# A change to a kernel

A Trainium2 kernel in raw Bass. Each change is traced through the code before it is run; then its result is given, and at the end why.

## The inputs

From the reference program:

~~~python
kernel_name = 'mk_seq_postln_d1_jaxref_r4_234f24'
~~~

The reference program's inputs, by name, type and shape:

~~~text
L0_attn_x: float32 [8, 512, 256]
L0_attn_Wq: float32 [256, 256]
L0_attn_Wk: float32 [256, 256]
L0_attn_Wv: float32 [256, 512]
L0_attn_Wg: float32 [256, 512]
L0_attn_Wo: float32 [512, 256]
L0_attn_gn_weight: float32 [128]
L0_ffn_w_gate: int32 [768, 256]
L0_ffn_w_up: int32 [768, 256]
L0_ffn_w_down: int32 [256, 768]
~~~

## The kernel

This version passes the check below. Parts that the changes do not touch are left out, as marked.

~~~python
from contextlib import ExitStack
import numpy as np
import concourse.bass as bass
from concourse import mybir
F32 = mybir.dt.float32
F32R = mybir.dt.float32r
I32 = mybir.dt.int32
ALU = mybir.AluOpType
ACT = mybir.ActivationFunctionType
P = 128
D = 256
KD = D // P
# ... lines 13 to 20 left out
TS = SEQ // P
# ... lines 22 to 24 left out
X1T_LAG, DOWN_LAG = 3, 6
# ... lines 26 to 29 left out
PACKED = NATURAL + 1
# ... lines 31 to 52 left out
def build_block(nc, xT, x, w_proj, w_o, gn, w_ffn, rope, rope_by_row, out, k_rows, x1_rows):
    tokens = x.shape[0]
    NT = tokens // P
    NSEQ = NT // TS
    LAST = NT + DOWN_LAG + 2
    with ExitStack() as ctx:
# ... lines 59 to 165 left out
        qk_done, v_done, g_done = sem("qk_done"), sem("v_done"), sem("g_done")
# ... lines 167 to 173 left out
        v_copied, g_gated = sem("v_copied"), sem("g_gated")
        scores_done, masked = sem("scores_done"), sem("masked")
        o_done, state_done = sem("o_done"), sem("state_done")
        state_half, state_kept = sem("state_half"), sem("state_kept")
        update_done, mid_kept, next_kept, recalled = sem("update_done"), sem("mid_kept"), sem("next_kept"), sem("recalled")
        squared, ms_ready, rms_ready, y_ready = sem("squared"), sem("ms_ready"), sem("rms_ready"), sem("y_ready")
        yT_done, yT_high, yT_split = sem("yT_done"), sem("yT_high"), sem("yT_split")
        wo_done, z1_ready, z1_stats, z1_moments = sem("wo_done"), sem("z1_ready"), sem("z1_stats"), sem("z1_moments")
# ... lines 182 to 188 left out
        down_done, z2_ready, z2_stats, z2_moments = sem("down_done"), sem("z2_ready"), sem("z2_stats"), sem("z2_moments")
# ... lines 190 to 195 left out
        def at(n, lag):
            s = n + lag
            return s, s // TS, s % TS
# ... lines 199 to 269 left out
        def qk_bank(s, t):
            if s >= PACKED:
                return packed_rows(s, 1)
            return row_bank(t, 0 if natural(s) else 2)
        def v_bank(s, t):
            if s >= PACKED:
                return packed_rows(s, 3)
            if not natural(s):
                return row_bank(t, 0)
            return b_ffn[1] if is_slot(s, 0) else row_bank(t, 1 if without_down(s) else 2)
        def g_bank(s, t):
            if s >= PACKED:
                return packed_rows(s, 4)
            return b_ffn[0] if is_slot(s, 0) else row_bank(t, 3)
        def wo_bank(s, t):
            n = s - 2
            if n + 3 >= NT:
                return b_rows[LAST_ROWS["out", n]]
            return packed_rows(n + 3, 2) if n + 3 > PACKED else row_bank(t, 4)
        def down_bank(s, t):
            n = s - DOWN_LAG
            if n + 7 >= NT:
                return b_rows[LAST_ROWS["down", n]]
            return packed_rows(n + 7, 0) if n + 7 >= PACKED else row_bank(t + 1, 1)
        def x1_bank(s, t):
            return b_head[0] if isinstance(s, int) and s >= NT else b_ffn[(3 * t) % 2]
        def back(q, t, lag):
# ... lines 297 to 305 stand in the diff
            (NT + 3, 0): 1, (NT + 3, 2): 0}
        block = ctx.enter_context(nc.Block())
        @block.sync
        def _(sp):
            def load_xT(pair, ring):
                sp.dma_start(xT_raw[:, ring], xT[bass.ds(pair * P, P), :].rearrange("p (k n) -> p k n", k=KD)).then_inc(xT_in[ring], 16)
            def load_x(pair, ring):
                rows = x[bass.ds(pair * 2 * P, 2 * P), :].rearrange("(a p) d -> p a d", p=P)
                sp.dma_start(x_sb[:, 2 * ring:2 * ring + 2, :], rows).then_inc(x_in[ring], 16)
            def load_w_proj(c):
                for k in range(KD):
                    sp.dma_start(wp_raw[:, c, k], w_proj[c, k]).then_inc(wp_in[KD * c + k], 16)
            load_xT(0, 0)
            load_w_proj(0)
            load_w_proj(1)
            load_w_proj(2)
            sp.dma_start(rope_sb[:, 0], rope[0]).then_inc(rope_in[0], 16)
            sp.dma_start(rope_sb[:, 1], rope[1]).then_inc(rope_in[1], 16)
            load_xT(1, 1)
            sp.dma_start(wo_raw[:], w_o).then_inc(wo_in, 16)
            sp.dma_start(gn_sb[:], gn).then_inc(gn_in, 16)
            load_x(0, 0)
            sp.wait_ge(wp_split, 3 * KD)
            for c in range(NFP):
                if c == 1:
                    sp.wait_ge(xT_split, 2)
                    load_xT(2, 0)
# ... lines 333 to 339 left out
            def slot(s, q, t):
# ... lines 341 to 349 left out
                if t % 2 == 0 and exists(m) and (not isinstance(s, int) or m + 4 < NT):
                    qm, tm = back(q, t, 3)
                    sp.wait_ge(z1_ready, m + 1)
# ... lines 353 to 364 left out
            def move_k(n):
                sp.wait_ge(scores_done, n)
# ... lines 367 to 399 left out
        def _(pe):
# ... lines 401 to 409 left out
            row_stages = [(0, v_copied), (DOWN_LAG + 1, z2_ready), (0, rot_parts), (0, g_gated), (2, z1_ready)]
            first_row_stages = [row_stages[2], row_stages[1], row_stages[0], *row_stages[3:]]
            turn_stages = [(2, yT_split), (0, qkT_kept)]
            def split_product(dst, stat, mov, begun=False, more=False, last_waits=None):
                n = len(stat)
                for i in range(n):
# ... lines 416 to 418 left out
                    for j, (a, b) in enumerate(passes):
                        if last_waits and i == n - 1 and j == len(passes) - 1:
                            last_waits()
                        mm = pe.matmul(dst, a, b, start=(i == 0 and j == 0 and not begun),
                                       stop=(i == n - 1 and j == len(passes) - 1 and not more),
                                   skip_group_check=begun or more)
# ... lines 425 to 448 left out
            def project(s, q, t, c, done):
# ... lines 450 to 460 left out
                elif without_down(s):
                    if c == 0 and s > 1:
                        pe.wait_ge(g_gated, s)
                    if c == 1 and exists(s - 3):
                        pe.wait_ge(z1_ready, s - 2)
                    elif c == 1:
                        pe.wait_ge(rot_parts, s)
                    if c == 2:
                        pe.wait_ge(v_copied, s + 1)
# ... lines 470 to 473 left out
                elif s == PACKED:
                    pe.wait_ge(z2_ready, s - 6)
                elif s > PACKED:
                    pe.wait_ge(z1_ready, s - 2)
# ... lines 478 to 492 left out
                elif is_slot(s, 1) and c == 1:
                    split_product(dst[:], stat[:1], mov[:1], more=True)
                    turn_qk(0, 0, 0)
                    mm = split_product(dst[:], stat[1:], mov[1:], begun=True)
# ... lines 497 to 506 left out
            def keys_and_queries(s, q, t, last_waits=None):
# ... lines 508 to 511 left out
                if s > PACKED:
                    pe.wait_ge(g_gated, s)
                elif s == PACKED:
                    pe.wait_ge(z1_ready, s - 2)
# ... lines 516 to 528 left out
            def free_heads(s, q, t):
# ... lines 530 to 544 left out
                if tn < TS - 1:
                    pe.wait_ge(v_copied, n + 1)
# ... lines 547 to 550 left out
            def recall_and_score(s, q, t):
# ... lines 552 to 556 left out
                if exists(n):
# ... lines 558 to 569 left out
                    mm.then_inc(scores_done, 1)
            def turn_x1(s, q, t):
                n, tn = s - X1T_LAG, back(q, t, X1T_LAG)[1]
# ... lines 573 to 588 left out
            def retain(s, q, t):
# ... lines 590 to 593 left out
                pe.wait_ge(v_copied, n + 1)
# ... lines 595 to 616 left out
            def turn_y(s, q, t):
                n = s - 2
                if exists(n):
                    pe.wait_ge(y_ready, n + 1)
                    if n + 3 > PACKED:
                        if n + 3 == PACKED + 1 or n + 3 >= NT:
                            pe.wait_ge(qkT_kept, turned_before(n + 3) + (1 if n + 3 >= NT else 0))
                        pe.wait_ge(yT_split, n)
                    else:
                        wait_bank(s, 0, turn_stages)
                    if is_slot(s, NATURAL):
                        pe.wait_ge(q_first_copied, 1)
                    for h in range(H):
                        dst = b_turn[:, h * P:(h + 1) * P]
                        if chunked(n) and h % 2:
                            dst = turned(dst)
                        mm = pe.transpose(dst, y[:, h * P:(h + 1) * P], ident[:])
                    mm.then_inc(yT_done, 1)
            def heads_ready(s):
# ... lines 636 to 641 left out
                pe.wait_ge(v_copied, n + 1)
# ... lines 643 to 653 left out
            def recall(m):
                for a in range(2):
                    if a == 0 and m % TS == 0:
                        continue
                    kept = states[:, m % 2] if a == 0 else state_mid
                    for h in range(H):
                        mm = pe.matmul(o_of(m, h)[out_rows(h, a)], queries(m, h, a), kept[half(h), h // 2],
                                       start=h < 2, stop=False, skip_group_check=True)
                return mm
            def retain_chunks(m):
                for h in range(H):
                    for a in range(2):
                        mm = pe.matmul(o_of(m, h)[out_rows(h, a)], attn[half(a), h, 0:CHUNK],
                                       v_sb[half(a), m % 2, h * DV:(h + 1) * DV],
                                       start=False, stop=True, skip_group_check=True)
                mm.then_inc(o_done, 1)
            def heads(s):
                n, m = s - 1, s - 2
                if m >= CHUNKED:
                    recall(m)
                for h in range(H):
                    for a in range(2):
                        opened = m >= CHUNKED and (m % TS > 0 or (a + h) % 2 == 1)
                        mm = pe.matmul(scores_of(n, h)[half(a)], qkT[half(h), 2 + h // 2, half(a)], queries(n, h, a),
                                       start=h < 2 and not opened, stop=True, skip_group_check=True)
                mm.then_inc(scores_done, 1)
                for c in range(H // 2):
                    for a in range(2 if n % TS < TS - 1 else 1):
                        for h in (2 * c, 2 * c + 1):
                            mm = pe.matmul(update_of(n, a)[half(h), c * DV:(c + 1) * DV],
                                           qk[half(a), n % 2, 256 + h * DK:256 + (h + 1) * DK],
                                           v_sb[half(a), n % 2, h * DV:(h + 1) * DV],
                                           start=c == 0, stop=True, skip_group_check=True)
                mm.then_inc(update_done, 1)
                if m >= CHUNKED:
                    pe.wait_ge(scores_done, n + 1)
                    retain_chunks(m)
            def last_recalls():
                n = NT - 1
                def recall_beside_scores(a):
                    for c in range(H // 2):
                        for i in range(2):
                            h = 2 * c + a
                            pe.matmul(o_of(n, h)[half(i)], queries(n, h, i), states[half(h), n % 2, c],
                                      start=a == 0 and c == 0, stop=False, skip_group_check=True)
                            h = 2 * c + 1 - a
                            q = qT[half(h), n // 2 % 2, c, (n % 2) * P:(n % 2 + 1) * P]
                            mm = pe.matmul(scores_of(n, h)[half(i)], qkT[half(h), 2 + c, half(i)], q,
                                           start=a == 0 and c == 0, stop=True, skip_group_check=True)
# ... lines 703 to 712 stand in the diff
                pe.wait_ge(masked, n + 1)
                for h in range(H):
                    mm = pe.matmul(o_of(n, h), attn[:, h, :], v_sb[:, n % 2, h * DV:(h + 1) * DV],
                                   start=False, stop=True, skip_group_check=True)
                mm.then_inc(o_done, 1)
            def gate_up_block(s, q, t, j, wide, last_waits=None):
                if not ffn_slot(s):
                    return
                f, ring = s - FFN_LAG, ((t - FFN_LAG) // 2) % 2
                hb, dst = 3 * (t % 2) + j, b_ffn[ffn_at(s, j)]
                if j == 0 or s >= NT - 1:
                    behind = 2 if s < NT - 1 or t % 2 == 0 or s == NT - 1 and dst is x1_bank(s, t) else 3
                    behind = 3 if moved_x1(s - 3) else behind
                    pe.wait_ge(x1T_split, s - behind)
                if s < PACKED:
                    if j == 0 and t > 0:
                        pe.wait_ge(state_half, halves_to(s - 1, q, t - 1))
                elif j == 0 and s < NT and t > 0:
                    pe.wait_ge(next_kept, nexts_to(s - 1))
                bb, jb = ffn_before(s, j)
                if ffn_slot(bb):
                    pe.wait_ge(h_ready[jb], bb - FFN_LAG + 1)
                mov = [(x1T_hi[:, ring, k, :], x1T_lo[:, ring, k, :]) for k in range(KD)]
                for kind in range(2):
                    stat = [(gate_up(wf_hi, k, kind, hb), gate_up(wf_lo, k, kind, hb) if wide else None)
                            for k in range(KD)]
                    mm = split_product(dst[:, kind * 256:(kind + 1) * 256], stat, mov,
                                       last_waits=last_waits if kind == 1 else None)
                mm.then_inc(ffn_done[j], 1)
            def attention_out(s, q, t, free=None, last_waits=None):
                n = s - 2
                if exists(n):
                    pe.wait_ge(yT_split, n + 1)
                    if is_slot(s, 2):
                        pe.wait_ge(wo_split, 1)
                    if without_down(s):
                        pe.wait_ge(rot_parts, s + 1)
                    elif free:
                        pe.wait_ge(*free)
                    elif n + 3 > PACKED:
                        pe.wait_ge(z2_ready, n - 3)
                    else:
                        wait_bank(s, 4, first_row_stages if natural(s) else row_stages)
                    stat = [(yT_hi[:, h * P:(h + 1) * P], yT_lo[:, h * P:(h + 1) * P]) for h in range(H)]
                    mov = [(wo_hi[:, h, :], wo_lo[:, h, :]) for h in range(H)]
                    split_product(wo_bank(s, t)[:, 0:D], stat, mov, last_waits=last_waits).then_inc(wo_done, 1)
            def down(s, q, t, wide, parts=(0, 1, 2), free=None, begun=False, more=False):
                n = s - DOWN_LAG
                if not exists(n):
                    return
                ring, at = ((t - DOWN_LAG) // 2) % 2, (t % 2) * P
                if not begun:
                    if free:
                        pe.wait_ge(*free)
                    else:
                        wait_bank(s + 1, 1, row_stages)
                for i, j in enumerate(parts):
                    pe.wait_ge(h_split[j], s - FFN_LAG if t % 2 == 0 else s - FFN_LAG - 1)
                    stat = [(h_hi[:, ring, hb, at:at + P], h_lo[:, ring, hb, at:at + P]) for hb in (j, 3 + j)]
                    mov = [(down_w(wf_hi, hb), down_w(wf_lo, hb) if wide else None) for hb in (j, 3 + j)]
                    mm = split_product(down_bank(s, t)[:, 0:D], stat, mov, begun or i > 0, more or i < len(parts) - 1)
                if not more:
                    mm.then_inc(down_done, 1)
# ... lines 776 to 782 left out
            def first_projection(s, q, t):
                if natural(s):
                    project(s, q, t, 0, qk_done)
                else:
                    project(s, q, t, 1, v_done)
            def to_projections(s, q, t, wide):
                q1, t1 = q, t - 1
                gate_up_block(s - 1, q1, t1, 1, wide)
                down(s - 1, q1, t1, wide)
                if natural(s) and not is_slot(s, FFN_LAG + 1):
                    project(s, q, t, 1, v_done)
# ... lines 794 to 796 left out
                if gate_first(s, t):
                    gate_up_block(s - 1, q1, t1, 2, wide)
                    keys_and_queries(s, q, t, heads_free)
                else:
                    gate_up_block(s - 1, q1, t1, 2, wide, None if natural(s) else heads_free)
# ... lines 802 to 804 left out
                turn_y(s, q, t)
                project(s, q, t, 2, g_done)
            def to_outputs(s, q, t):
                if isinstance(s, int) and s <= FFN_LAG:
                    retain(s, q, t)
                    attention_out(s, q, t)
                else:
                    attention_out(s, q, t)
                    retain(s, q, t)
                if not is_slot(s, 0):
                    turn_qk(s, q, t)
            def slot(s, q, t, wide):
                if is_slot(s, FFN_LAG + 1):
                    gate_up_block(s - 1, q, t - 1, 0, wide)
                else:
                    first_projection(s, q, t)
                to_projections(s, q, t, wide)
                gate_up_block(s, q, t, 0, wide)
                to_outputs(s, q, t)
            def packed_slot(s, wide):
                q, t = s // TS, s % TS
                ready = lambda: heads_ready(s)
                down(*at(s - 7, DOWN_LAG), wide, free=(g_gated, s) if s == PACKED else (v_copied, s))
                if s > PACKED:
                    gate_up_block(*at(s, -1), 0, wide)
                gate_up_block(*at(s, -1), 1, wide)
                if s > PACKED:
                    turn_y(*at(s - 3, 2))
                keys_and_queries(s, q, t)
                gate_up_block(*at(s, -1), 2, wide, ready if s == PACKED else None)
# ... lines 835 to 861 stand in the diff
                turn_y(*at(NT - 1, 2))
                gate_up_block(*at(NT + 1, 0), 0, wide)
                gate_up_block(*at(NT, 0), 1, wide)
                attention_out(*at(NT - 1, 2), free=(z2_ready, NT - 5))
                gate_up_block(*at(NT, 0), 2, wide)
                down(*at(NT - 5, DOWN_LAG), wide, (2,), free=(z1_ready, NT - 1), more=True)
# ... lines 868 to 875 stand in the diff
                gate_up_block(*at(NT + 3, 0), 1, wide)
                down(*at(NT - 4, DOWN_LAG), wide, (1,), begun=True, more=True)
# ... lines 878 to 886 stand in the diff
                down(*at(NT - 2, DOWN_LAG), wide, (0,), begun=True, more=True)
                down(*at(NT - 2, DOWN_LAG), wide, (2,), begun=True)
                down(*at(NT - 1, DOWN_LAG), wide, (2,), free=(z2_ready, NT - 2), more=True)
                down(*at(NT - 1, DOWN_LAG), wide, (0,), begun=True, more=True)
                down(*at(NT - 1, DOWN_LAG), wide, (1,), begun=True)
            def rest(wide):
                for s in range(FFN_LAG + 1, PACKED):
                    slot(s, s // TS, s % TS, wide)
                for s in range(PACKED, NT):
                    packed_slot(s, wide)
                drain(wide)
            pe.wait_ge(ones_filled, 1)
            warm(WARM_UP)
            pe.wait_ge(consts, 1)
            for s in range(FFN_LAG + 1):
                first_projection(s, s // TS, s % TS)
                to_projections(s, s // TS, s % TS, False)
                to_outputs(s, s // TS, s % TS)
            s = FFN_LAG + 1
            first_projection(s, s // TS, s % TS)
            sum_wide()
            project(s, s // TS, s % TS, 1, v_done)
            pe.wait_ge(wide_known, 2)
            some_wide = pe.value_load(wide_flag[0:1, 0:1])
            with pe.If(some_wide == 0):
                rest(False)
            with pe.Else():
                rest(True)
        @block.scalar
        def _(act):
            def split_xT(s, q, t):
                ring, at = t // 2, (t % 2) * P
                act.wait_ge(xT_in[ring], 16 * (q + 1))
                if exists(s - 4):
                    act.wait_ge(g_done, s - 3)
                act.copy(xT_hi[:, ring, :, at:at + P], xT_raw[:, ring, :, at:at + P]).then_inc(xT_high, 1)
            def keep_qk(s, q, t):
                n = s - 1
                if exists(n) and not moved(n):
                    act.wait_ge(qkT_done, turned_before(n) + 1)
                    if exists(n - 1):
                        act.wait_ge(scores_done, n)
                    first = 0 if natural(n) else 2
                    act.copy(qkT[:, first:4], b_turn[:, first * P:512].rearrange("p (b n) -> p b n", n=P)).then_inc(
                        qkT_kept, 1)
# ... lines 932 to 951 left out
            def copy_v(s, q, t):
                if exists(s):
# ... lines 954 to 958 left out
                    act.copy(v_sb[:, t % 2], v_bank(s, t)[:]).then_inc(v_copied, 1)
            def split_x1T(s, q, t):
                n = s - X1T_LAG
                if exists(n):
                    ring, at = ((t - 3) // 2) % 2, ((t - 3) % 2) * P
                    if moved_x1(n):
                        act.wait_ge(x1_moved, x1_moves(n))
                    else:
                        act.wait_ge(x1T_done, x1_turns(n) + 1)
                    if exists(n - 4):
                        act.wait_ge(ffn_done[2], n - 2 if (t - 3) % 2 == 0 else n - 3)
                    src = x1T_raw if moved_x1(n) else x1_bank(s, t)[:, 0:KD * P].rearrange("p (k n) -> p k n", k=KD)
                    act.copy(x1T_hi[:, ring, :, at:at + P], src).then_inc(x1T_high, 1)
            def gate_v(s, q, t):
                if exists(s):
                    act.wait_ge(g_done, s + 1)
                    if exists(s - 4):
                        act.wait_ge(y_ready, s - 3)
                    if not chunked(s):
                        act.activation(g_sb[:, t], g_bank(s, t)[:], ACT.Silu).then_inc(g_gated, 1)
# ... lines 979 to 984 left out
                    last.then_inc(g_gated, 1)
            def split_y(s, q, t):
                n = s - 2
                if exists(n):
                    act.wait_ge(yT_done, n + 1)
                    if exists(n - 1):
                        act.wait_ge(wo_done, n)
                    act.copy(yT_hi[:], b_turn[:]).then_inc(yT_high, 1)
            def mean_squares(s, q, t):
                n, tn = s - 1, back(q, t, 1)[1]
                if exists(n):
                    act.wait_ge(o_done, n + 1)
                    if exists(n - 2):
                        act.wait_ge(ms_ready, n - 1)
                    for h in range(H):
                        if h > 0 or exists(n - 1):
                            act.wait_ge(squared, 4 * n + h)
                        act.activation(sq[:], o_of(n, h), ACT.Square, scale=float(DV) ** -0.5,
                                       accum_out=ms[:, tn % 2, h:h + 1]).then_inc(squared, 1)
            def gate(s, t, j):
                if not ffn_slot(s):
                    return
                u, f = ffn_at(s, j), s - FFN_LAG
                act.wait_ge(ffn_done[j], f + 1)
                bb, jb = ffn_before(s, j)
                if ffn_slot(bb):
                    act.wait_ge(h_ready[jb], bb - FFN_LAG + 1)
                act.activation(act_g[:, u], b_ffn[u][:, 0:256], ACT.Silu, scale=SCALE).then_inc(silu_done[j], 1)
# ... lines 1013 to 1039 left out
            def steady_slot(s, q, t):
                prev = (s - 1, *back(q, t, 1))
                mean_squares(*prev)
                keep_qk(s, q, t)
                copy_v(s, q, t)
                gate(s - 1, t - 1, 1)
# ... lines 1046 to 1048 left out
                gate(s - 1, t - 1, 2)
                split_xT(s + 3, *back(q, t, -3))
                copy_first_q()
                turn_q(s, q, t, 0)
                split_x1T(s, q, t)
                split_y(s, q, t)
                turn_q(s, q, t, 1)
                split_h(s - 1, t - 1, 2)
                gate_v(s, q, t)
                gate(s, t, 0)
                turn_first_q()
            def packed_slot(s):
                q, t = s // TS, s % TS
                b, tb = s - 1, (s - 1) % TS
                if s == PACKED:
                    mean_squares(*at(s - 2, 1))
                else:
                    if not moved_x1(s - 4):
                        split_x1T(*at(s - 4, X1T_LAG))
                    gate_v(*at(s, -1))
                if exists(s + 3):
                    split_xT(*at(s, 3))
                keep_qk(s, q, t)
                if s > PACKED:
                    gate(b, tb, 0)
                gate(b, tb, 1)
                if s > PACKED:
# ... lines 1076 to 1084 stand in the diff
                if s > PACKED:
                    mean_squares(*at(s - 2, 1))
                copy_v(s, q, t)
            def early_slot(s, q, t):
                prev = (s - 1, *back(q, t, 1))
                if s == 0:
                    copy_v(s, q, t)
                    gate_v(s, q, t)
                    split_xT(s + 2, *back(q, t, -2))
                    act.wait_ge(consts, 1)
                    act.copy(causal_chunk[half(0)], causal[half(0), 0:CHUNK])
                    act.copy(causal_chunk[half(1)], causal[half(1), CHUNK:P]).then_inc(chunk_filled, 1)
                    return
                keep_qk(s, q, t)
                if s == 4:
                    sum_low_ffn(2)
                split_xT(s + 2, *back(q, t, -2))
                copy_v(s, q, t)
                if s == 1 or s == 2:
                    split_ffn(s - 1)
                if s == 4:
                    sum_low_ffn(3)
                split_x1T(s, q, t)
                split_y(s, q, t)
                if s == 2 or s == 3:
                    split_ffn(2 * s - 2)
                gate_v(s, q, t)
                if s == 4:
                    sum_low_ffn(4)
                mean_squares(s, q, t)
# ... lines 1115 to 1120 left out
            def first_ffn_slot(s, q, t):
                keep_qk(s, q, t)
                copy_v(s, q, t)
                gate(s - 1, t - 1, 0)
                split_xT(s + 2, *back(q, t, -2))
                gate(s - 1, t - 1, 1)
                split_h(s - 1, t - 1, 0)
                gate(s - 1, t - 1, 2)
                split_h(s - 1, t - 1, 1)
                split_x1T(s, q, t)
                split_y(s, q, t)
                split_h(s - 1, t - 1, 2)
                gate_v(s, q, t)
                gate(s, t, 0)
            def slot(s, q, t, ahead):
                prev = (s - 1, *back(q, t, 1))
                if not natural(s):
                    steady_slot(s, q, t)
                    return
                if s <= FFN_LAG:
                    early_slot(s, q, t)
                    return
                if s == FFN_LAG + 1:
                    first_ffn_slot(s, q, t)
                    return
                mean_squares(*prev)
                keep_qk(s, q, t)
                gate(s - 1, t - 1, 1)
                split_h(s - 1, t - 1, 0)
                split_h(s - 1, t - 1, 1)
                split_xT(s + 2, *back(q, t, -2))
                copy_v(s, q, t)
                gate(s - 1, t - 1, 2)
                split_x1T(s, q, t)
                split_y(s, q, t)
                split_h(s - 1, t - 1, 2)
# ... lines 1157 to 1167 stand in the diff
                mean_squares(*at(NT - 2, 1))
                gate(NT - 1, 3, 0)
                split_h(NT - 1, 3, 0)
                mean_squares(*at(NT - 1, 1))
                split_x1T(*at(NT - 3, X1T_LAG))
                split_y(*at(NT - 2, 2))
                gate(NT, 0, 0)
                split_h(NT, 0, 0)
                split_y(*at(NT - 1, 2))
                gate(NT + 1, 1, 0)
                gate(NT, 0, 1)
                split_h(NT + 1, 1, 0)
                split_h(NT, 0, 1)
                gate(NT, 0, 2)
                split_x1T(*at(NT - 2, X1T_LAG))
                split_h(NT, 0, 2)
                gate(NT + 1, 1, 1)
                gate(NT + 1, 1, 2)
                split_x1T(*at(NT - 1, X1T_LAG))
                split_h(NT + 1, 1, 1)
                split_h(NT + 1, 1, 2)
                gate(NT + 2, 2, 1)
                gate(NT + 3, 3, 1)
                split_h(NT + 2, 2, 1)
                split_h(NT + 3, 3, 1)
                gate(NT + 2, 2, 2)
                gate(NT + 2, 2, 0)
                split_h(NT + 2, 2, 2)
                split_h(NT + 2, 2, 0)
                gate(NT + 3, 3, 0)
                gate(NT + 3, 3, 2)
# ... lines 1199 to 1213 left out
        def _(dve):
# ... lines 1215 to 1310 left out
            def finish_q(s, q, t):
                if not natural(s) and has_q(s, t):
# ... lines 1313 to 1317 left out
                    if not (isinstance(s, int) and s < NATURAL + 3):
                        dve.wait_ge(scores_done, s - 1 if t % 2 else s - 2)
# ... lines 1320 to 1352 left out
            def add_q(s, q, t):
                if has_q(s, t):
                    pair, block = q_block(t)
                    dve.wait_ge(q_parts, s - 6)
                    dve.wait_ge(scores_done, s if t % 2 else s - 1)
# ... lines 1358 to 1370 left out
            def norm_1(s, q, t):
                n, tn = s - X1T_LAG, back(q, t, X1T_LAG)[1]
                if exists(n):
# ... lines 1374 to 1376 left out
                    if exists(n - 8):
                        dve.wait_ge(z2_ready, n - 7)
# ... lines 1379 to 1398 left out
            def mask(s, q, t):
                n = s - 1
                if exists(n):
                    dve.wait_ge(scores_done, n + 1)
# ... lines 1403 to 1422 left out
            def split_x1T(s, q, t):
                n = s - X1T_LAG
                if exists(n):
                    ring, at = ((t - 3) // 2) % 2, ((t - 3) % 2) * P
                    dve.wait_ge(x1T_high, n + 1)
                    src = x1T_raw if moved_x1(n) else x1_bank(s, t)[:, 0:KD * P].rearrange("p (k n) -> p k n", k=KD)
                    dve.tensor_tensor(x1T_lo[:, ring, :, at:at + P], src,
                                      x1T_hi[:, ring, :, at:at + P].bitcast(F32), ALU.subtract).then_inc(x1T_split, 1)
            def split_y(s, q, t):
                n = s - 2
                if exists(n):
                    dve.wait_ge(yT_high, n + 1)
                    dve.tensor_tensor(yT_lo[:], b_turn[:], yT_hi[:].bitcast(F32), ALU.subtract).then_inc(yT_split, 1)
# ... lines 1436 to 1466 left out
            def gated_output(s, q, t):
                n, tn = s - 1, back(q, t, 1)[1]
                if exists(n):
                    dve.wait_ge(rms_ready, n + 1)
                    dve.wait_ge(g_gated, n + 1)
# ... lines 1472 to 1478 left out
            def residual_1(s, q, t):
                n, (qn, tn) = s - 2, back(q, t, 2)
                if exists(n):
# ... lines 1482 to 1485 left out
                    dve.tensor_tensor(z1[:], wo_bank(s, t)[:, 0:D], x_sb[:, tn, :], ALU.add).then_inc(z1_ready, 1)
                    dve.wait_ge(z1_ready, n + 1)
                    dve.bn_stats(st1[:], z1[:]).then_inc(z1_stats, 1)
            def moments_1(n, waited=False):
                if exists(n):
                    if not waited:
                        dve.wait_ge(z1_stats, n + 1)
                    dve.bn_aggr(mv1[:], st1[:]).then_inc(z1_moments, 1)
            def residual_2(s, q, t):
                n, tn = s - DOWN_LAG, back(q, t, DOWN_LAG)[1]
                if exists(n):
# ... lines 1497 to 1499 left out
                    dve.scalar_tensor_tensor(z2[:, tn % 2], down_bank(s, t)[:, 0:D], SCALE * SCALE, x1_of(n),
                                             ALU.mult, ALU.add).then_inc(z2_ready, 1)
            def stats_2(s, q, t):
                n, tn = s - DOWN_LAG, back(q, t, DOWN_LAG)[1]
                if exists(n):
                    dve.wait_ge(z2_ready, n + 1)
# ... lines 1506 to 1521 left out
            def steady_slot(s, q, t):
# ... lines 1523 to 1534 left out
                split_x1T(s, q, t)
                add_lower(s, q, t)
                split_y(s, q, t)
# ... lines 1538 to 1542 left out
                moments_1(s - 2, waited=True)
            def packed_slot(s):
                q, t = s // TS, s % TS
                b, tb = s - 1, (s - 1) % TS
                if s > PACKED and not moved_x1(s - 4):
                    split_x1T(*at(s - 4, X1T_LAG))
# ... lines 1549 to 1554 left out
                if s > PACKED:
                    hidden(b, tb, 0)
                hidden(b, tb, 1)
                if s > PACKED:
                    split_y(*at(s - 3, 2))
# ... lines 1560 to 1562 left out
                hidden(b, tb, 2)
                moments_2(s - 7, (s - 7) % TS)
                if s > PACKED:
                    residual_1(*at(s - 3, 2))
                    moments_1(s - 3)
# ... lines 1568 to 1570 left out
                if moved_x1(s - 4):
                    split_x1T(*at(s - 4, X1T_LAG))
                norm_1(*at(s - 3, X1T_LAG))
# ... lines 1574 to 1580 left out
            def early_slot(s, q, t):
# ... lines 1582 to 1595 left out
                split_x1T(s, q, t)
# ... lines 1597 to 1602 left out
                split_y(s, q, t)
# ... lines 1604 to 1612 left out
                moments_1(s - 2)
            def first_ffn_slot(s, q, t):
# ... lines 1615 to 1624 left out
                split_x1T(s, q, t)
                add_lower(s, q, t)
                split_y(s, q, t)
# ... lines 1628 to 1631 left out
                moments_1(s - 2, waited=True)
            def slot(s, q, t):
# ... lines 1634 to 1636 left out
                    return
                if s <= FFN_LAG:
                    early_slot(s, q, t)
                    return
                if s == FFN_LAG + 1:
                    first_ffn_slot(s, q, t)
                    return
                norm_2(*prev)
                norm_1(s, q, t)
                rotate_cos(s, q, t)
                rotate_sin(s, q, t)
                gated_output(*prev)
                hidden(s - 1, t - 1, 1)
                residual_2(*prev)
                stats_2(*prev)
                rotate(s, q, t)
                moments_2(s - DOWN_LAG - 1, back(q, t, DOWN_LAG + 1)[1], waited=True)
                hidden(s - 1, t - 1, 2)
                mask(s, q, t)
                split_x1T(s, q, t)
                add_lower(s, q, t)
                split_y(s, q, t)
                add_upper(s, q, t)
                residual_1(s, q, t)
                hidden(s, t, 0)
                moments_1(s - 2, waited=True)
            def drain():
# ... lines 1664 to 1671 stand in the diff
                hidden(NT - 1, 3, 0)
                moments_1(NT - 3)
                gated_output(*at(NT - 2, 1))
                norm_1(*at(NT - 3, X1T_LAG))
                residual_2(*at(NT - 7, DOWN_LAG))
                stats_2(*at(NT - 7, DOWN_LAG))
                moments_2(NT - 7, 1)
                split_x1T(*at(NT - 3, X1T_LAG))
                residual_2(*at(NT - 6, DOWN_LAG))
                split_y(*at(NT - 2, 2))
                gated_output(*at(NT - 1, 1))
                hidden(NT, 0, 0)
                stats_2(*at(NT - 6, DOWN_LAG))
                residual_1(*at(NT - 2, 2))
                moments_2(NT - 6, 2)
                split_y(*at(NT - 1, 2))
                moments_1(NT - 2)
                hidden(NT + 1, 1, 0)
                norm_2(*at(NT - 7, DOWN_LAG + 1))
                hidden(NT, 0, 1)
                norm_1(*at(NT - 2, X1T_LAG))
                norm_2(*at(NT - 6, DOWN_LAG + 1))
                residual_1(*at(NT - 1, 2))
                moments_1(NT - 1)
                hidden(NT, 0, 2)
                split_x1T(*at(NT - 2, X1T_LAG))
                norm_1(*at(NT - 1, X1T_LAG))
                hidden(NT + 1, 1, 1)
                hidden(NT + 1, 1, 2)
                split_x1T(*at(NT - 1, X1T_LAG))
                residual_2(*at(NT - 5, DOWN_LAG))
                stats_2(*at(NT - 5, DOWN_LAG))
# ... lines 1704 to 1732 left out
        def _(pool):
# ... lines 1734 to 1759 left out
            def rms_norm(s, q, t):
                n, tn = s - 1, back(q, t, 1)[1]
                if exists(n):
                    pool.wait_ge(squared, 4 * n + 4)
                    if exists(n - 2):
                        pool.wait_ge(y_ready, n - 1)
                    pool.tensor_tensor(ms_eps[:, tn % 2], ms[:, tn % 2], eps[:], ALU.add).then_inc(ms_ready, 1)
                    pool.wait_ge(ms_ready, n + 1)
                    pool.tensor_tensor(rms[:, tn % 2], ms_eps[:, tn % 2], half_neg[:], ALU.pow).then_inc(rms_ready, 1)
# ... lines 1769 to 1785 left out
            def steady_slot(s, q, t):
                prev = (s - 1, *back(q, t, 1))
                inv_std_1(*prev)
                rms_norm(*prev)
# ... lines 1790 to 1795 left out
            def packed_slot(s):
                b, tb = s - 1, (s - 1) % TS
                if s == PACKED:
                    inv_std_1(*at(s - 3, 2))
                    rms_norm(*at(s - 2, 1))
                elif exists(s + 2):
                    split_xT(*at(s, 2))
                split_h(b, tb, 0)
                split_h(b, tb, 1)
                inv_std_2(*at(s - 7, DOWN_LAG + 1))
                if s > PACKED:
                    inv_std_1(*at(s - 3, 2))
                split_h(b, tb, 2)
                if s > PACKED:
                    rms_norm(*at(s - 2, 1))
            def slot(s, q, t, ahead):
                if not natural(s):
                    steady_slot(s, q, t)
                    return
                before = (s - 1, *back(q, t, 1))
                if s <= FFN_LAG + 1:
                    rms_norm(*before)
                    inv_std_1(*before)
                else:
                    inv_std_1(*before)
                    rms_norm(*before)
                split_h(s - 1, t - 1, 0)
                split_h(s - 1, t - 1, 1)
                if ahead:
                    split_xT(s + 2, *back(q, t, -2))
                if is_slot(s, 0):
                    scale_wo()
                inv_std_2(s, q, t)
                split_h(s - 1, t - 1, 2)
            def drain():
                split_h(NT - 1, 3, 1)
                split_h(NT - 1, 3, 2)
                rms_norm(*at(NT - 2, 1))
                inv_std_1(*at(NT - 3, 2))
                split_h(NT - 1, 3, 0)
                rms_norm(*at(NT - 1, 1))
                inv_std_2(*at(NT - 7, DOWN_LAG + 1))
                split_h(NT, 0, 0)
                inv_std_2(*at(NT - 6, DOWN_LAG + 1))
                inv_std_1(*at(NT - 2, 2))
                split_h(NT + 1, 1, 0)
                split_h(NT, 0, 1)
                inv_std_1(*at(NT - 1, 2))
                split_h(NT, 0, 2)
                split_h(NT + 1, 1, 1)
                split_h(NT + 1, 1, 2)
                inv_std_2(*at(NT - 5, DOWN_LAG + 1))
                split_h(NT + 2, 2, 1)
                split_h(NT + 3, 3, 1)
                inv_std_2(*at(NT - 4, DOWN_LAG + 1))
                split_h(NT + 2, 2, 2)
                split_h(NT + 2, 2, 0)
                split_h(NT + 3, 3, 0)
                split_h(NT + 3, 3, 2)
                inv_std_2(*at(NT - 3, DOWN_LAG + 1))
                inv_std_2(*at(NT - 2, DOWN_LAG + 1))
                pool.wait_ge(last_var, 1)
                pool.tensor_tensor(rs2[:, (NT - 1) % 2], ve2[:, (NT - 1) % 2], half_neg[:, 0:1], ALU.pow).then_inc(last_rstd, 1)
            for s in range(PACKED):
                slot(s, s // TS, s % TS, True)
            for s in range(PACKED, NT):
                packed_slot(s)
            drain()
# ... lines 1864 to 1895 left out
~~~

## The check

Each version is built for the chip and then run in the instruction-level simulator with its race detector on. The run must end, and the outputs must be finite and agree with the reference within bounds. A version can fail by a data race, a semaphore race, a deadlock, NaN or inf, wrong values, a read of memory that it has not written, or a refusal by the build. The simulator fills memory that was never written with NaN and refuses most reads of bytes that still belong to an earlier tile.

## Change 1, to the kernel above

~~~diff
--- before.py
+++ after.py
@@ -297,9 +297,8 @@
             d = t - lag
             return q + d // TS, d % TS
         LAST_ROWS = {
-            ("down", NT - 7): 1, ("out", NT - 3): 0, ("down", NT - 6): 0, ("out", NT - 2): 1, ("out", NT - 1):
-            0, ("down", NT - 5): 1, ("down", NT - 4): 0, ("down", NT - 3): 1, ("down", NT - 2): 0, ("down", NT
-            - 1): 1}
+            ("down", NT - 7): 0, ("out", NT - 3): 1, ("down", NT - 6): 1, ("out", NT - 2): 0, ("out", NT - 1): 1,
+            ("down", NT - 5): 0, ("down", NT - 4): 1, ("down", NT - 3): 0, ("down", NT - 2): 1, ("down", NT - 1): 0}
         LAST_FFN_BANKS = {
             (NT - 1, 1): 0, (NT - 1, 2): 1, (NT - 1, 0): 0, (NT, 0): 1, (NT + 1, 0): 0, (NT, 1): 1, (NT, 2):
             0, (NT + 1, 1): 1, (NT + 1, 2): 0, (NT + 2, 1): 1, (NT + 3, 1): 0, (NT + 2, 2): 1, (NT + 2, 0): 0,
@@ -703,10 +702,10 @@
                     return mm
                 pe.wait_ge(next_kept, nexts_to(n - 1))
                 recall_beside_scores(0).then_inc(recalled, 1)
-                recall(n - 1)
+                recall(n - 1).then_inc(recalled, 1)
                 pe.wait_ge(recalled, 1)
                 recall_beside_scores(1).then_inc(scores_done, 1)
-                pe.wait_ge(scores_done, n + 1)
+                pe.wait_ge(recalled, 2)
                 retain_chunks(n - 1)
             def last_retain():
                 n = NT - 1
@@ -835,27 +834,30 @@
                 if s > PACKED:
                     attention_out(*at(s - 3, 2), last_waits=ready)
                 heads(s)
+                if s == PACKED:
+                    project(s, q, t, 2, g_done)
                 project(s, q, t, 1, v_done)
-                project(s, q, t, 2, g_done)
+                if s > PACKED:
+                    project(s, q, t, 2, g_done)
                 turn_x1(s, q, t)
                 if not moved(s):
                     turn_qk(s, q, t)
             def drain(wide):
-                down(*at(NT - 7, DOWN_LAG), wide, (0,), free=(g_gated, NT), more=True)
+                down(*at(NT - 7, DOWN_LAG), wide, (0,), free=(v_copied, NT), more=True)
                 down(*at(NT - 7, DOWN_LAG), wide, (2,), begun=True, more=True)
+                turn_y(*at(NT - 3, 2))
                 gate_up_block(*at(NT - 1, 0), 1, wide)
-                turn_y(*at(NT - 3, 2))
                 gate_up_block(*at(NT - 1, 0), 2, wide)
                 heads_ready(NT)
                 last_recalls()
-                attention_out(*at(NT - 3, 2), free=(v_copied, NT))
+                attention_out(*at(NT - 3, 2), free=(g_gated, NT))
                 gate_up_block(*at(NT - 1, 0), 0, wide)
                 down(*at(NT - 6, DOWN_LAG), wide, (2,), free=(z1_ready, NT - 2), more=True)
                 down(*at(NT - 6, DOWN_LAG), wide, (1,), begun=True, more=True)
                 last_retain()
                 down(*at(NT - 7, DOWN_LAG), wide, (1,), begun=True)
+                turn_y(*at(NT - 2, 2))
                 turn_x1(*at(NT - 3, X1T_LAG))
-                turn_y(*at(NT - 2, 2))
                 down(*at(NT - 6, DOWN_LAG), wide, (0,), begun=True)
                 gate_up_block(*at(NT, 0), 0, wide)
                 attention_out(*at(NT - 2, 2), free=(z2_ready, NT - 6))
@@ -868,8 +870,8 @@
                 turn_x1(*at(NT - 2, X1T_LAG))
                 gate_up_block(*at(NT + 1, 0), 1, wide)
                 gate_up_block(*at(NT + 1, 0), 2, wide)
+                down(*at(NT - 5, DOWN_LAG), wide, (0,), begun=True, more=True)
                 turn_x1(*at(NT - 1, X1T_LAG))
-                down(*at(NT - 5, DOWN_LAG), wide, (0,), begun=True, more=True)
                 down(*at(NT - 5, DOWN_LAG), wide, (1,), begun=True)
                 down(*at(NT - 4, DOWN_LAG), wide, (0,), free=(z1_ready, NT), more=True)
                 gate_up_block(*at(NT + 2, 0), 1, wide)
@@ -878,9 +880,9 @@
                 down(*at(NT - 4, DOWN_LAG), wide, (2,), begun=True)
                 gate_up_block(*at(NT + 2, 0), 2, wide)
                 gate_up_block(*at(NT + 2, 0), 0, wide)
-                down(*at(NT - 3, DOWN_LAG), wide, (1,), free=(z2_ready, NT - 4), more=True)
                 gate_up_block(*at(NT + 3, 0), 0, wide)
                 gate_up_block(*at(NT + 3, 0), 2, wide)
+                down(*at(NT - 3, DOWN_LAG), wide, (1,), free=(z2_ready, NT - 4), more=True)
                 down(*at(NT - 3, DOWN_LAG), wide, (2,), begun=True, more=True)
                 down(*at(NT - 2, DOWN_LAG), wide, (1,), free=(z2_ready, NT - 3), more=True)
                 down(*at(NT - 3, DOWN_LAG), wide, (0,), begun=True)
@@ -1076,9 +1078,12 @@
                     split_y(*at(s - 3, 2))
                 split_h(b, tb, 0)
                 split_h(b, tb, 1)
-                gate(b, tb, 2)
+                if s > PACKED:
+                    gate(b, tb, 2)
                 turn_q(s, q, t, 0)
                 turn_q(s, q, t, 1)
+                if s == PACKED:
+                    gate(b, tb, 2)
                 split_h(b, tb, 2)
                 if moved_x1(s - 4):
                     split_x1T(*at(s - 4, X1T_LAG))
@@ -1157,11 +1162,11 @@
                 gate_v(s, q, t)
                 gate(s, t, 0)
             def drain():
+                split_x1T(*at(NT - 4, X1T_LAG))
+                keep_qk(*at(NT - 1, 1))
                 gate_v(*at(NT - 1, 0))
-                keep_qk(*at(NT - 1, 1))
-                split_x1T(*at(NT - 4, X1T_LAG))
+                split_y(*at(NT - 3, 2))
                 gate(NT - 1, 3, 1)
-                split_y(*at(NT - 3, 2))
                 split_h(NT - 1, 3, 1)
                 gate(NT - 1, 3, 2)
                 split_h(NT - 1, 3, 2)
@@ -1664,8 +1669,8 @@
                 norm_2(*at(NT - 8, DOWN_LAG + 1))
                 gated_output(*at(NT - 3, 1))
                 split_x1T(*at(NT - 4, X1T_LAG))
+                split_y(*at(NT - 3, 2))
                 hidden(NT - 1, 3, 1)
-                split_y(*at(NT - 3, 2))
                 hidden(NT - 1, 3, 2)
                 residual_1(*at(NT - 3, 2))
                 mask(*at(NT - 1, 1))
~~~

### Trace

1. The diff, hunk by hunk.
- `LAST_ROWS`: every drain entry flips between `b_rows[0]` and `b_rows[1]`.
- `last_recalls`: `recall(n - 1)` now increments `recalled`; `scores_done >= n + 1` becomes `recalled >= 2`.
- PE `packed_slot`: at `s == PACKED` the g projection (`c=2`, `g_done`) runs before the v projection (`c=1`, `v_done`).
- PE `drain`: `free=` waits `g_gated`/`v_copied` swapped; `turn_y(NT-3)`, `turn_y(NT-2)`, down NT-5 part 0 and down NT-3 part 1 moved.
- ACT `packed_slot`: at `s == PACKED`, `gate(b, tb, 2)` moves after `turn_q`.
- ACT `drain`: order becomes `split_x1T`, `keep_qk`, `gate_v`, `split_y`, `gate`.
- DVE `drain`: `split_y(NT-3)` precedes `hidden(NT-1, 3, 1)`.

2. `LAST_ROWS` with the swapped waits. Before, down NT-7 took `b_rows[1]` after `g_gated >= NT`, and out NT-3 took `b_rows[0]` after `v_copied >= NT`. So in slot NT-1 g sits in row 1 and v in row 0. Now down NT-7 takes row 0 after `v_copied >= NT` and out NT-3 takes row 1 after `g_gated >= NT`: each wait matches the reader of its bank. The later chain: down NT-6 on row 1 waits `z1_ready >= NT-2` (residual of out NT-3, row 1); out NT-2 on row 0 waits `z2_ready >= NT-6` (down NT-7, row 0); out NT-1 on row 1 waits `z2_ready >= NT-5`; down NT-5 on row 0 waits `z1_ready >= NT-1`; down NT-4 on row 1 waits `z1_ready >= NT`; NT-3, NT-2, NT-1 alternate 0, 1, 0 on `z2_ready` NT-4, NT-3, NT-2. DVE reads through the same `wo_bank` and `down_bank`. Every link pairs with its bank.

3. `recalled`. Values: `recall_beside_scores(0)` gives 1, `recall(n-1)` gives 2, both from PE matmuls. The Trainium skill, "TensorE: Matmul & The Clock Gate", states that matmuls start and end in program order, so `>= 1` is met by the first increment. `recall` returns `mm`: m = NT-2 has `m % TS` = 2 (drain passes t=3 for NT-1), so both halves run. Is a row-tile conflict opened? `retain_chunks(n-1)` writes `o_of(n-1, h)` after `recalled >= 2`, so it is behind `recall(n-1)`. It is no longer behind `recall_beside_scores(1)`, which writes `o_of(n, ·)` and `scores_of(n, ·)` from row tile `half(h)`. The Trainium skill, "PSUM — Partial Sum Buffer", warns that two row tiles writing one bank at once collide. In `heads`, `opened` ties the `start` of `scores_of(n, h)` to `recall(m)`, with `(a + h) % 2 == 1`, which indicates that `scores_of(n)` shares banks with `o_of(n-1)`. `recall_beside_scores(1)` writes scores for h = 0 and 2 from row tile `half(0)`; `retain_chunks` starts h=0, a=0 from `half(0)` and a=1 from `half(1)`. `o_of`, `scores_of` and `out_rows` are left out, so bank and quadrant overlap cannot be fixed. This stays a possible conflict.

4. The g projection at `s == PACKED`. `project` holds:
`elif s == PACKED: pe.wait_ge(z2_ready, s - 6)`, then `elif s > PACKED: pe.wait_ge(z1_ready, s - 2)`.
Lines 470 to 473 stand before them and are left out; they take one of the two columns. Rows per packed slot run in stage order 0 down, 1 qk, 2 out, 3 v, 4 g. For s > PACKED, v (stage 3) reuses the qk row and g (stage 4) reuses the out row, read by `residual_1` of n = s-3, hence `z1_ready >= s-2`: the printed branch serves g. At PACKED stage 2 is skipped (`attention_out` only for `s > PACKED`). Then down is first, qk second, and g reuses the down row, read by `residual_2` of n = s-7: `z2_ready >= s-6` agrees. `down` at PACKED+1 waits `v_copied >= s`, `keys_and_queries` waits `g_gated >= s`. With alternation down(P)=X, qk(P)=Y, and down(P+1) freed by v, qk(P+1) freed by g, v and g of slot P must take different rows: g=X, v=Y, down(P+1)=Y, qk(P+1)=X. Each projection keeps its own wait and its own bank.

5. Deadlock at PACKED? PE now needs `z2_ready >= P-6` before `v_done`. DVE `residual_2(P-7)` needs `down_done` from the head of the slot and precedes `moments_2(s-7)`, so it does not depend on `v_copied` of slot P on the printed lines. `gate_v` waits `y_ready >= s-3` and runs in ACT slot P+1, unchanged. `g_done` only comes earlier; `split_xT` reads it for `xT_hi` reuse: `g_done >= s-3` frees the `xT_hi` columns of tile s-4.

6. That wait deserves a run. `split_xT(s)` overwrites `xT_hi[:, ring, :, at:at+P]`, last used by tile s-4, after `g_done >= s-3`. For tile P the overwrite is `split_xT(P+4)`, issued in ACT `packed_slot(P+1)` as `split_xT(*at(s, 3))`, waiting `g_done >= P+1`. Before the change g was the last projection of tile P, so this covered the v projection's read of `xT_hi`. Now v follows g. Does another wait order the v read before the overwrite? ACT slot P ends with `copy_v(s, q, t)`, which copies `v_bank` and so must wait `v_done >= P+1` (lines 954 to 958, left out, hold the waits of a PSUM read that passes). ACT is strict FIFO and `split_xT(P+4)` is issued after that wait. The `xT_hi` write is ordered. The low half is written by POOL `split_xT(*at(s, 2))` in slot P+2; its waits are left out, but a low half is formed from the high half, and `xT_high` is the semaphore ACT raises for it, which carries the order forward.

7. ACT `gate(b, tb, 2)` after `turn_q` at PACKED. PE `gate_up_block(s-1, 2, ready)` calls `heads_ready` inside its last pass, before `ffn_done[2]`. If `heads_ready` needed `turn_q`, the old order would have hung, so it does not; the new order needs `turn_q` free of `silu_done[2]`. `turn_q` waits are left out; DVE `hidden(b, tb, 2)` follows lines 1560 to 1562, also unseen. `gate` carries its own waits `ffn_done[j]` and `h_ready[jb]`, and `split_h(b, tb, 2)` still follows it.

8. Drain head. PE: down NT-7 needs `v_copied >= NT` (last ACT packed op), then `turn_y(NT-3)`: `y_ready >= NT-2`, `qkT_kept >= turned_before(NT)+1`, `yT_split >= NT-3`. ACT: `split_x1T(NT-4)` needs `ffn_done[2] >= NT-6` and `x1T_done` or `x1_moved`, from slot NT-1; `keep_qk(NT-1)`; `gate_v` needs `y_ready >= NT-4`; `split_y` needs `yT_done >= NT-2`. DVE: `gated_output(NT-3)` needs `g_gated >= NT-2`, met earlier; `split_x1T`; `split_y` needs `yT_high`. PE `gate_up_block(NT-1, 1)` then waits `x1T_split`, already given. No cycle. `b_turn` is guarded by `qkT_kept` and `yT_split`.

9. Later moves. `turn_y(NT-2)` waits `y_ready >= NT-1`; DVE `gated_output(NT-2)` precedes `norm_1(NT-3)` and needs `retain_chunks(NT-2)`, issued earlier. `turn_x1` writes `x1_bank` = `b_head[0]`, not `b_turn`. Down NT-5 part 0 needs `h_split[0]` from `split_h(NT+1, 1, 0)`, before ACT `split_x1T(NT-1)`. Down NT-3 part 1 keeps its `z2_ready` wait and still opens its group before parts 2 and 0. All three have their producers upstream.

10. Weighing. Bank flips, counts and drain order close on printed lines. The riskiest access is `retain_chunks(n-1)` beside `recall_beside_scores(1)`, ordered against its own accumulators by `pe.wait_ge(recalled, 2)` but not against the scores writes; the overlap is indicated, not shown. Next is the v read of `xT_hi` at PACKED, closed by ACT `copy_v`. No fault is certain; a pass is forecast, with a PSUM row-tile conflict as the likeliest failure.

Verdict before the run: it passes the check (chance of passing: 57 in 100).

### Result

The version failed with a data race.

~~~text
PsumBankConflict: PSUM bank conflict (core 0): PE WRITE(b_head0) and the earlier PE WRITE(b_head0) both use PSUM bank 3, partitions 64-95, and nothing orders them: the earlier instruction is PE instruction #3483 and engine PE is only synchronized with PE instructions through #3475. PSUM collision: two Tensor Engine matmuls from different row tiles (stationary operands at SBUF partitions 0 and 64, tiling mode 64x64) write the same PSUM bank quadrant (partitions 64-127 and 64-127) without ordering. The PE array runs different row tiles of one tiling mode concurrently; on trn2 this is NRT error 1004 (PSUM_COLLISION) at 4 or more fp32 columns per matmul and silently wrong sums at 1-2 columns.
Prior Instruction I-4795 :  PE Matmult out=[dt.float32@b_head0_set+32896:[[512, 64], [1, 128]]] in=[dt.float32@qT_set+896:[[1024, 64], [1, 128]], dt.float32@qkT_set+448:[[512, 64], [1, 64]]] start_tensor_calc=False stop_tensor_calc=True tile_size=(64, 64) tile_position=(0, 64)  update:S[scores_done]++1
Current Instruction I-4798 :  PE Matmult out=[dt.float32@b_head0_set+33024:[[512, 64], [1, 128]]] in=[dt.float32@v_sb_set+65536:[[1024, 64], [1, 128]], dt.float32@attn_set+32768:[[512, 64], [1, 64]]] start_tensor_calc=False stop_tensor_calc=True tile_size=(64, 64) tile_position=(64, 64) 
~~~

## Trying a fix

Step 3 found it: instruction #3483 belongs to `retain_chunks(n - 1)`, from row tile 64; the earlier matmul, whose update is `scores_done`, ends `recall_beside_scores(1)`, from row tile 0. `recalled >= 2` stops before those scores. Both write bank 3, partitions 64-95; the wait must cover `scores_done`.

~~~diff
--- before.py
+++ after.py
@@ -703,8 +703,8 @@
                 pe.wait_ge(next_kept, nexts_to(n - 1))
                 recall_beside_scores(0).then_inc(recalled, 1)
-                recall(n - 1).then_inc(recalled, 1)
+                recall(n - 1)
                 pe.wait_ge(recalled, 1)
                 recall_beside_scores(1).then_inc(scores_done, 1)
-                pe.wait_ge(recalled, 2)
+                pe.wait_ge(scores_done, n + 1)
                 retain_chunks(n - 1)
             def last_retain():
~~~

The increment of `scores_done` to `n + 1` sits on the last matmul of `recall_beside_scores(1)`, behind `recall(n - 1)` in program order, so the wait covers both. It depends only on earlier PE work and cannot deadlock. `recalled` returns to one increment, which its remaining wait counts. The bank flips and drain moves stay; the part of the drain behind this point has not yet been checked and could hide a second fault. Chance of passing: 86 in 100.

The patched version passed the check.

The pass confirms that the restored wait on `scores_done` cures the fault, and the other hunks passed with it, none tested alone; the patched version was not run on a chip. Given up is the whole `last_recalls` hunk, so `retain_chunks` can no longer overlap the last scores. The cause says "instruction #3483 belongs to `retain_chunks(n - 1)`"; the message gives #3483 to the earlier instruction, the last matmul of `recall_beside_scores(1)`.

## Why change 1 failed

The deciding rule comes from the message and from the Trainium skill, "PSUM — Partial Sum Buffer", which agree: different row tiles of one tiling mode may not write one bank × quadrant at once, and program order does not separate them. Before the change, `pe.wait_ge(scores_done, n + 1)` held these writes apart, as it does in `heads`. A run on a chip could be affected: at 128 fp32 columns per matmul the message names NRT error 1004, for writes that overlap in time.

The trace in hindsight. Step 3 found the pair, then stopped at "This stays a possible conflict". Step 10 then weighed it wrongly. It conceded that "the overlap is indicated, not shown", yet it forecast a pass although it had shown nothing that separates the banks, and it named for the riskiest access a wait that it admitted did not close it. Its claim that bank flips, counts and drain order "close on printed lines" also said too much, since `packed_rows` and many of the waits are among the lines left out.

The printed code weighed against that forecast. `heads` puts `pe.wait_ge(scores_done, n + 1)` directly before `retain_chunks(m)`, a wait by PE on its own matmul. There, `opened` drops `start` on the scores once `recall(m)` has begun, which makes sense only if `scores_of(n)` and `o_of(n - 1)` share banks. `recall(n - 1)` already preceded the last scores in `last_recalls`, so the new wait was strictly weaker.

Step 9 also misread a wait, without bearing on the fault: down NT-5 has s = NT+1 and t = 1, so it waits for `h_split[0]` at `s - FFN_LAG - 1`. If `split_h` counts once per slot, as `h_ready` likely does, that is met by `split_h(NT - 1, 3, 0)`, not by `split_h(NT + 1, 1, 0)`.

The second suspicion, the v read of `xT_hi` at `PACKED`, is not what the run reported. The patched version keeps that projection order and the new drain order, and it passed.

To carry over. When a change replaces a PE wait on PE's own semaphore before row-tiled matmuls, list the matmuls that the new wait no longer covers.
